# A change to a kernel

A Trainium2 kernel in raw Bass. Each change is traced through the code before it is run; then its result is given, and at the end why.

## The inputs

From the reference program:

~~~python
kernel_name = 'mk_metaformer_d2_conv_nhwc256_r4_8f92ba'
~~~

The reference program's inputs, by name, type and shape:

~~~text
x: float32 [4, 16, 16, 64]
L0_conv_Wq: float32 [64, 64]
L0_conv_Wk: float32 [64, 64]
L0_conv_Wv: float32 [64, 64]
L0_conv_w_lr: float32 [64]
L0_conv_w_forget: float32 [64]
L0_conv_w_eta: float32 [64]
L0_conv_w1_0: float32 [64, 128]
L0_conv_w2_0: float32 [128, 64]
L0_conv_w1_1: float32 [64, 128]
L0_conv_w2_1: float32 [128, 64]
L0_ffn_Wr: float32 [64, 8]
L0_ffn_br: float32 [8]
L0_ffn_ln_g: float32 [8, 64]
L0_ffn_ln_b: float32 [8, 64]
L0_ffn_W1: float32 [8, 64, 256]
L0_ffn_b1: float32 [8, 256]
L0_ffn_W2: float32 [8, 256, 64]
L0_ffn_b2: float32 [8, 64]
L1_conv_w1: float32 [1, 1, 64, 16]
L1_conv_b1: float32 [1, 1, 1, 16]
L1_conv_w2: float32 [3, 3, 64, 16]
L1_conv_b2: float32 [1, 1, 1, 16]
L1_conv_w3: float32 [1, 1, 64, 1]
L1_conv_b3: float32 [1, 1, 1, 1]
L1_ffn_U_i: float32 [64, 64]
L1_ffn_V_i: float32 [64, 64]
L1_ffn_b_i: float32 [64]
L1_ffn_U_f: float32 [64, 64]
L1_ffn_V_f: float32 [64, 64]
L1_ffn_b_f: float32 [64]
L1_ffn_U_c: float32 [64, 64]
L1_ffn_V_c: float32 [64, 64]
L1_ffn_b_c: float32 [64]
L1_ffn_U_o: float32 [64, 64]
L1_ffn_V_o: float32 [64, 64]
L1_ffn_b_o: float32 [64]
~~~

## The kernel

This version passes the check below. Parts that the changes do not touch are left out, as marked.

~~~python
from contextlib import ExitStack
import concourse.bass as bass
from concourse import mybir
import numpy as np
F32 = mybir.dt.float32
ALU = mybir.AluOpType
ACT = mybir.ActivationFunctionType
AX = mybir.AxisListType.X
B, T, C, D = 4, 16, 16, 64
DE = 128
NTOK = B * T * C
NT = NTOK // 128
E, H, HC = 8, 256, 2
W = 16
S = W * W
PADW = W + 2
KAPPA = 0.044715
RT2PI = float(np.sqrt(2.0 / np.pi))
LSTM_UN = 32
FILL, FILL_N = 4, 512
LEAD = 6
AFTER = (8, 14, 10, 4, 0, 20, 4, 28)
BUSY = (10, 4, 4, 2, 2, 0, 5, 5, 4, 0, 4, 2)
MEM_UN = 4
TP = T + MEM_UN
def wide(ap, n):
    return bass.AP(ap.tensor, ap.offset, [*ap.ap, [0, n]])
def mid(ap, n):
    return bass.AP(ap.tensor, ap.offset, [ap.ap[0], [0, n], *ap.ap[1:]])
def build(nc, i_, out):
    with ExitStack() as ctx:
        def sb(name, shape):
            return ctx.enter_context(nc.sbuf_tensor(name, shape, F32))
        names = {}
        def sem(name):
            if name not in names:
                names[name] = ctx.enter_context(nc.semaphore(name))
            return names[name]
        bk = ctx.enter_context(nc.psum_tensor("bk", [128, 8, 512], F32))
        ident = sb("ident", [128, 128])
        wqkv = sb("wqkv", [128, 3 * D])
        wgate = sb("wgate", [128, 3])
# ... lines 43 to 58 left out
        b3 = sb("b3", [128, 1])
        lu = sb("lu", [D + 1, 3, D])
        lv = sb("lv", [D, 3, D])
        notfirst = sb("notfirst", [128, NT * E])
# ... lines 63 to 80 left out
        KK = sb("KK", [128, NT, 2 * D])
        QV = sb("QV", [128, NT, 2 * D])
# ... lines 83 to 89 left out
        mem = sb("mem", [128, 5 * B * 2 * DE])
        def part(base, n, k):
            return mem[:, base:base + n * k].rearrange("p (n k) -> p n k", n=n)
        WB = B * 2 * DE
        P = part(0, B, 2 * DE)
        M = part(WB, B, 2 * DE)
        Me = part(2 * WB, B, 2 * DE)
        Pf = part(3 * WB, B, 2 * DE)
        Q = part(4 * WB, B, 2 * DE)
        w21T = sb("w21T", [128, B, DE])
# ... lines 100 to 119 left out
        FW = sb("FW", [128, 2 * DE])
# ... lines 121 to 123 left out
        XT = KK
        x2A = sb("x2A", [128, NTOK])
        t1T = sb("t1T", [128, NTOK])
        L = sb("L", [128, NT, E])
# ... lines 128 to 140 left out
        yT = [sb(f"yT{n}", [128, NTOK // 2]) for n in range(2)]
        fold = sb("fold", [128, D])
        pick3 = sb("pick3", [128, E])
        halves = QV[:, :, :].rearrange("p n c -> p (n c)")
        W3 = halves[:, 0:NTOK // 2].bitcast(mybir.dt.bfloat16)
        sel = halves[:, NTOK // 2:NTOK].bitcast(mybir.dt.bfloat16)
        rest = KK[:, :, :].rearrange("p n c -> p (n c)")
        c1a = sb("c1a", [D + 1, D + 1])
        c1b = sb("c1b", [D + 1, D + 1])
        xcT = x2A[0:D + 1]
        img = [sb(f"img{n}", [128, PADW, PADW]) for n in range(2)]
        zim = [sb(f"zim{n}", [128, PADW, PADW]) for n in range(2)]
        rz = [sb(f"rz{n}", [128, S]) for n in range(2)]
        sc0 = sb("sc0", [128, NT, D + 1])
        b3n = sb("b3n", [128, 1])
        A3 = part(3 * WB - NT * D, NT, D)
        scanned = part(3 * WB, NT, D + 1)
        prod = part(4 * WB, NT, D + 1)
        t3T = part(0, S + 2 * LSTM_UN, B)[0:D + 1]
        hring = sb("hring", [D + 1, LSTM_UN, B])
        hist = part((S + 2 * LSTM_UN) * B, S + LSTM_UN, B)[0:D]
        lvh = sb("lvh", [D + 1, 3, D])
        gp = sb("gp", [D, B, 3])
        og = sb("og", [D, B])
        cs = [sb(f"cs{n}", [D, B, 3]) for n in range(2)]
        warm = sb("warm", [1, 2])
        idle = ctx.enter_context(nc.sbuf_tensor("idle", [128, 128 + FILL_N], mybir.dt.bfloat16))
        def inner(t):
            return t[:, 1:1 + W, 1:1 + W]
        block = ctx.enter_context(nc.Block())
        @block.sync
        def _(sp):
            sp.dma_start(xs[:, :, :], i_["x"]).then_inc(sem("ld_x"), 16)
            for dst, key, s in ((ident[:, :], "ident", "ld_id"), (wqkv[:, :], "wqkv", "ld_a"), (wgate[:, :], "wgate", "ld_a"),
                                (gaff[:, :], "gaff", "ld_g"), (gsel[:, :, :], "gsel", "ld_g"), (memw[:, :], "memw", "ld_m"),
                                (lng[:, :], "lng", "ld_w1"), (lnb[:, :], "lnb", "ld_w1"), (w1[:, :, :], "w1", "ld_w1"),
                                (w2[:, :, :, :], "w2", "ld_w2"), (b2[:, :], "b2", "ld_w2"),
                                (wr[D:128, :], "wr", "ld_r"), (br[:, :], "br", "ld_r"), (notfirst[:, :], "notfirst", "ld_r"),
                                (c1p[:, :, :], "c1p", "ld_c1"), (c1last[:, :], "c1last", "ld_c1"),
                                (w3[:, :], "w3", "ld_3"), (b3[:, :], "b3", "ld_3"), (cb2[:, :], "cb2", "ld_3"),
                                (lu[:, :, :], "lu", "ld_l"), (lv[:, :, :], "lv", "ld_l"),
                                (cw[:, :, :, :], "cw", "ld_cw")):
                sp.dma_start(dst, i_[key]).then_inc(sem(s), 16)
            sp.wait_ge(sem("x_done"), 1)
            sp.dma_start(out, xs[:, :, :]).then_inc(sem("stored"), 16)
            sp.wait_ge(sem("stored"), 16)
        @block.gpsimd
        def _(pool):
            nc.gpsimd.memset(idle[:, :], 0.0)
            nc.gpsimd.memset(xnT[:, :], 0.0).then_inc(sem("idle"), 1)
            for t in (*kcur, h1T, dT, dh1T):
                nc.gpsimd.memset(t[:, :, :], 0.0)
            nc.gpsimd.memset(M[:, :, :], 0.0)
            nc.gpsimd.memset(gates[:, :, :, :], 0.0)
            nc.gpsimd.memset(lrtok[:, :], 0.0)
            nc.gpsimd.memset(kk[:, :, S:], 0.0)
            nc.gpsimd.memset(vT[:, :, S:], 0.0)
            nc.gpsimd.memset(sc0[:, :, :], 0.0)
            nc.gpsimd.memset(gp[:, :, :], 0.0)
            for t in (*img, *zim):
                nc.gpsimd.memset(t[:, :, :], 0.0)
            nc.gpsimd.memset(qq[:, :], 0.0)
            nc.gpsimd.memset(warm[:, :], 0.0).then_inc(sem("cleared"), 1)
            def prefetch(t, n):
                nc.gpsimd.tensor_copy(kcur[n][:, :, 0:C], kview(kk, t))
                nc.gpsimd.tensor_copy(vcur[n][:, :, :], kview(vT, t))
                nc.gpsimd.tensor_copy(gcur[n][:, :, :], gates[:, :, :, bass.ds(t, 1)].rearrange("p g b o -> p g (b o)"))
                nc.gpsimd.tensor_copy(lrcur[n][:, :], lrtok[:, bass.ds(t, 1)]).then_inc(sem("pre"), 1)
            def kview(tile, t, lo=0):
                return tile[lo:128, :, bass.ds(t * C, C)]
            pool.wait_ge(sem("cleared"), 1)
            pool.wait_ge(sem("gates"), 5)
            pool.wait_ge(sem("kkT_a"), 2)
            pool.wait_ge(sem("kkT_v"), 2)
            prefetch(0, 0)
            with nc.gpsimd.Fori(0, T, MEM_UN) as i:
                for u in range(MEM_UN):
                    t = i + u
                    n = u % 2
                    pool.wait_ge(sem("pre"), t + 1)
                    pool.wait_ge(sem("m_new"), t + 1)
                    nc.gpsimd.tensor_tensor(Me[:, :, :], M[:, :, :], wide(gcur[n][:, 0, :], 2 * DE), ALU.mult)
                    nc.gpsimd.tensor_tensor(Pf[:, :, :], P[:, :, :], wide(gcur[n][:, 1, :], 2 * DE),
                                            ALU.mult).then_inc(sem("decayed"), 1)
                    pool.wait_ge(sem("decayed"), t + 1)
                    nc.gpsimd.tensor_tensor(Q[:, :, :], Pf[:, :, :], Me[:, :, :], ALU.add).then_inc(sem("Q"), 1)
                    prefetch(t + 1, 1 - n)
            pool.wait_ge(sem("pre"), T + 1)
            nc.gpsimd.memset(h1F[0:D, :], 0.0).then_inc(sem("h1F_zeros"), 1)
            nc.gpsimd.memset(w1g[:, :, :], 0.0)
            nc.gpsimd.memset(x2A[:, :], 0.0).then_inc(sem("zeros"), 1)
            pool.wait_ge(sem("zeros"), 1)
            pool.wait_ge(sem("ld_w1"), 48)
            nc.gpsimd.tensor_tensor(w1g[0:D, :, :], w1[0:D, :, :], wide(lng[:, :], H), ALU.mult).then_inc(sem("w1g"), 1)
            pool.wait_ge(sem("f_y"), 2)
            pool.wait_ge(sem("w1g"), 1)
            nc.gpsimd.memset(W3, 0.0).then_inc(sem("zeros3"), 1)
            HU = LSTM_UN // 2
            nc.gpsimd.memset(hring[:, :, :], 0.0).then_inc(sem("h_saved"), HU + 1)
            with nc.gpsimd.Fori(0, S, LSTM_UN) as i:
                for u in (0, HU):
                    pool.wait_ge(sem("h_new"), i + (u + HU + 1))
                    nc.gpsimd.tensor_copy(hist[:, bass.ds(i + u, HU), :], hring[0:D, u:u + HU, :]).then_inc(sem("h_saved"), HU)
        @block.tensor
        def _(pe):
            up = ident[64:128, 64:128]
            def busy(count, bank):
                for _ in range(count):
                    nc.tensor.matmul(bk[:, bank, 0:512], idle[:, 0:128], idle[:, 128:128 + 512], start=True, stop=True)
            def keep_busy(place, bank):
                for _ in range(BUSY[place]):
                    nc.tensor.matmul(bk[:, bank, 0:256], idle[:, 0:128], idle[:, 128:128 + 256], start=True, stop=True)
            pe.wait_ge(sem("idle"), 1)
            busy(AFTER[2], 7)
            pe.wait_ge(sem("ld_id"), 16)
            pe.wait_ge(sem("ln"), 1)
            for n in range(NT):
                ins = nc.tensor.transpose(bk[0:D, n // 4, (n % 4) * 128:(n % 4 + 1) * 128], xn[:, n, :], ident[:, :])
                if n % 4 == 3:
                    ins.then_inc(sem("xnT_ps"), 1)
            pe.wait_ge(sem("ld_a"), 32)
# ... lines 262 to 272 left out
            for n in range(NT):
                ins = nc.tensor.transpose(bk[:, n // 4, (n % 4) * 128:(n % 4 + 1) * 128], KK[:, n, :], ident[:, :])
            ins.then_inc(sem("kkT_ps"), 1)
            pe.wait_ge(sem("QV"), 2)
            for n in range(NT):
                ins = nc.tensor.transpose(bk[:, 4 + n // 4, (n % 4) * 128:(n % 4 + 1) * 128], QV[:, n, :], ident[:, :])
            ins.then_inc(sem("qvT_ps"), 1)
            pe.wait_ge(sem("ld_g"), 32)
# ... lines 281 to 285 left out
            pe.wait_ge(sem("ps_clear"), 1)
            with nc.tensor.Fori(0, T, MEM_UN) as i:
                for u in range(MEM_UN):
                    t1 = i + (u + 1)
# ... lines 290 to 298 left out
                    nc.tensor.transpose(bk[:, 2, 448:448 + D], kc[0:D, :, :].rearrange("p b c -> p (b c)"),
                                        ident[0:D, 0:D]).then_inc(sem("ktok_ps"), 1)
                    keep_busy(1, 0)
                    pe.wait_ge(sem("g0tok"), t1)
                    nc.tensor.transpose(bk[:, 0, 0:128], g0tok[:, :], ident[:, :]).then_inc(sem("g0T_ps"), 1)
                    for b in range(B):
                        ins = nc.tensor.transpose(bk[:, 3, 256 + b * D:256 + (b + 1) * D], P[D:128, b, 0:DE], up)
# ... lines 306 to 314 left out
                    for b in range(B):
                        ins = nc.tensor.transpose(bk[0:D, 4, b * DE:(b + 1) * DE], P[:, b, DE + D:2 * DE], ident[:, :])
                    ins.then_inc(sem("w21T_ps"), 1)
                    keep_busy(3, 7)
# ... lines 319 to 328 left out
                    pe.wait_ge(sem("g1tok"), t1)
                    nc.tensor.transpose(bk[:, 1, 128:256], g1tok[:, :], ident[:, :]).then_inc(sem("g1T_ps"), 1)
                    for b in range(B):
                        ins = nc.tensor.transpose(bk[0:D, 6, b * DE:(b + 1) * DE], P[:, b, DE:DE + D], ident[:, :])
# ... lines 333 to 353 left out
                    def grad21(b):
                        r = slice(32 * b, 32 * b + C)
                        nc.tensor.matmul(bk[:, 4 + b, 192:256], g1tok[r, :], dtok[r, :], start=True, stop=True)
                    grad21(0)
                    pe.wait_ge(sem("da1tok"), t1)
                    nc.tensor.transpose(bk[:, 1, 256:384], da1tok[:, :], ident[:, :]).then_inc(sem("da1T_ps"), 1)
                    grad21(1)
                    grad21(2)
# ... lines 362 to 441 left out
            def up_proj(g):
                for c in range(HC):
                    k = g * HC + c
                    if k >= 4:
                        pe.wait_ge(sem("hT"), k - 3)
                    nc.tensor.matmul(bk[:, 4 + k % 4, :], w1g[:, g % E, c * 128:(c + 1) * 128],
                                     x2A[:, g // E * 512:(g // E + 1) * 512], start=True, stop=True).then_inc(sem("hid_ps"), 1)
            def spread(g):
                if g >= 2:
                    pe.wait_ge(sem("hw"), g - 1)
                nc.tensor.matmul(bk[:, g % 2, :], sel[:, g % E * 128:(g % E + 1) * 128], W3[:, g // E * 512:(g // E + 1) * 512],
                                 start=True, stop=True).then_inc(sem("spread"), 1)
            def down_proj(g):
                hf, e = g // E, g % E
                if e == 0:
                    nc.tensor.matmul(bk[0:D, 2 + hf, :], b2[:, :], W8T[:, hf * 512:(hf + 1) * 512], start=True, stop=False,
                                     skip_group_check=True)
                pe.wait_ge(sem("hw"), g + 1)
                for c in range(HC):
                    ins = nc.tensor.matmul(bk[c * D:(c + 1) * D, 2 + hf, :], w2[:, e, c, :], hT[:, e, c, :],
                                           start=(e == 0 and c == 1), stop=(e == E - 1), skip_group_check=True)
                ins.then_inc(sem("down"), 1)
            def back(hf):
                pe.wait_ge(sem("yT"), hf + 1)
                for j in range(4):
                    ins = nc.tensor.matmul(bk[:, 2 + hf, j * D:(j + 1) * D], yT[hf][:, j * 128:(j + 1) * 128], fold[:, :],
                                           start=True, stop=True)
                ins.then_inc(sem("back"), 1)
# ... lines 470 to 473 left out
            for n in range(NT):
                ins = nc.tensor.transpose(bk[0:E, n // 4, (n % 4) * 128:(n % 4 + 1) * 128], W8[:, n, :], ident[:, :])
            ins.then_inc(sem("W8T_ps"), 1)
            for g in range(3, LEAD):
# ... lines 478 to 494 left out
            for n in range(NT):
                ins = nc.tensor.transpose(bk[0:D, 4 + n // 4, (n % 4) * 128:(n % 4 + 1) * 128], xn[:, n, :], ident[:, :])
                if n % 4 == 3:
                    ins.then_inc(sem("xcT_ps"), 1)
            pe.wait_ge(sem("xcT"), 2)
            for g in range(2):
# ... lines 501 to 503 left out
                ins.then_inc(sem("c1out"), 1)
            def taps(bank, kind, src, first, last):
                for k in range(9):
                    ins = nc.tensor.matmul(bk[:, bank, 0:S], cw[:, kind, k, :], src[:, k // 3:k // 3 + W, k % 3:k % 3 + W],
                                           start=(first and k == 0), stop=(last and k == 8), skip_group_check=True)
                return ins
            busy(AFTER[6], 0)
            pe.wait_ge(sem("ld_cw"), 16)
            pe.wait_ge(sem("img"), 2)
            taps(0, 0, img[0], True, False)
            taps(0, 1, img[1], False, True).then_inc(sem("z_ps"), 1)
            taps(1, 3, img[1], True, False)
            pe.wait_ge(sem("z"), 1)
            taps(0, 2, zim[0], False, True).then_inc(sem("z_ps"), 1)
            pe.wait_ge(sem("z"), 2)
            taps(1, 4, zim[0], False, True).then_inc(sem("z_ps"), 1)
            pe.wait_ge(sem("z"), 3)
            taps(1, 5, zim[1], False, True).then_inc(sem("z_ps"), 1)
            for g in range(2):
                pe.wait_ge(sem("rz"), g + 1)
                for c in range(2):
                    ins = nc.tensor.transpose(bk[:, 2 + g, c * 128:(c + 1) * 128], rz[g][:, c * 128:(c + 1) * 128], ident[:, :])
                ins.then_inc(sem("A3_ps"), 1)
            busy(AFTER[7], 0)
            pe.wait_ge(sem("ln"), 3)
            for n in range(NT):
                ins = nc.tensor.transpose(bk[0:D, 4 + n // 4, (n % 4) * 128:(n % 4 + 1) * 128], xn[:, n, :], ident[:, :])
                if n % 4 == 3:
                    ins.then_inc(sem("t3T_ps"), 1)
            pe.wait_ge(sem("ld_l"), 32)
            pe.wait_ge(sem("t3T"), 3)
            HU = LSTM_UN // 2
            def inputs_part(par, t):
                for g in range(3):
                    nc.tensor.matmul(bk[0:D, 3 * par + g, 0:HU * B], lu[:, g, :], t3T[:, bass.ds(t, HU), :] if not isinstance(t, int)
                                     else t3T[:, t:t + HU, :], start=True, stop=False, skip_group_check=True)
            inputs_part(0, 0)
            pe.wait_ge(sem("h_saved"), HU + 1)
            with nc.tensor.Fori(0, S, LSTM_UN) as i:
                for u in range(LSTM_UN):
                    for _ in range(FILL):
                        nc.tensor.matmul(bk[:, 7, 0:FILL_N], idle[:, 0:128], idle[:, 128:128 + FILL_N], start=True, stop=True)
                    pe.wait_ge(sem("h_new"), i + (u + 1))
                    for g in range(3):
                        nc.tensor.matmul(bk[0:D, 3 * (u // HU) + g, (u % HU) * B:(u % HU + 1) * B], lvh[:, g, :],
                                         hring[:, (u - 1) % LSTM_UN, :], start=False, stop=True,
                                         skip_group_check=True).then_inc(sem(f"gate{g}_ps"), 1)
                    if u == 1:
                        inputs_part(1, i + HU)
                    if u == HU + 1:
                        inputs_part(0, i + 2 * HU)
            pe.wait_ge(sem("h_saved"), S + HU + 1)
            for n in range(NT):
                b, c = n // 2, n % 2
                ins = nc.tensor.transpose(bk[:, 7, n * D:(n + 1) * D], hist[:, c * 128:(c + 1) * 128, b], ident[0:D, 0:D])
            ins.then_inc(sem("hs_ps"), 1)
        @block.scalar
        def _(act):
            def table(f):
                nc.scalar.activation(warm[:, 0:1], warm[:, 1:2], f)
            def root(n):
                act.wait_ge(sem("var"), n)
                nc.scalar.activation(sd[:, :], rs[:, :], ACT.Sqrt).then_inc(sem("std"), 1)
            act.wait_ge(sem("cleared"), 1)
            table(ACT.Sqrt)
            root(1)
            for n in range(2):
                act.wait_ge(sem("xnT_ps"), n + 1)
                nc.scalar.copy(xnT[0:D, n * 512:(n + 1) * 512], bk[0:D, n, :]).then_inc(sem("xnT"), 1)
            act.wait_ge(sem("qkv_ps"), 4)
            qkv = bk[:, 4:8, 0:384].rearrange("p k (n c) -> p k n c", n=2)
            nc.scalar.activation(qksq[:, :, :].rearrange("p (k n) c -> p k n c", n=2), qkv[:, :, :, 0:2 * D],
                                 ACT.Square).then_inc(sem("qksq"), 1)
# ... lines 577 to 580 left out
            for n in range(2):
                act.wait_ge(sem("glog"), n + 1)
                nc.scalar.activation(gS[:, n * 512:(n + 1) * 512], bk[0:3, 2 + n, :], ACT.Tanh, scale=0.5).then_inc(sem("gS"), 1)
            act.wait_ge(sem("kkT_ps"), 1)
            nc.scalar.copy(kk[:, 0:2, 0:S], bk[:, 0, :].rearrange("p (b s) -> p b s", b=2)).then_inc(sem("kkT_a"), 1)
# ... lines 586 to 588 left out
            def tokens(t):
                return t.rearrange("p (b c) -> p b c", b=B)[:, :, 0:C]
            with nc.scalar.Fori(0, T, MEM_UN) as i:
                for u in range(MEM_UN):
                    t1 = i + (u + 1)
# ... lines 594 to 597 left out
                    act.wait_ge(sem("ktok_ps"), t1)
                    nc.scalar.activation(ktok[:, :], bk[:, 2, 448:448 + D], ACT.Copy, scale=lr).then_inc(sem("ktok"), 1)
                    act.wait_ge(sem("g0T_ps"), t1)
                    nc.scalar.copy(g0T[:, :, :], tokens(bk[:, 0, 0:128])).then_inc(sem("g0T"), 1)
                    act.wait_ge(sem("w11T_ps"), t1)
                    nc.scalar.copy(w11T[:, :, :].rearrange("p b e -> p (b e)"), bk[:, 3, 256:512]).then_inc(sem("w11T"), 1)
                    act.wait_ge(sem("a0u"), t1)
                    nc.scalar.activation(a0t[:, :], a0u[:, :], ACT.Tanh, scale=RT2PI * KAPPA).then_inc(sem("a0t"), 1)
                    act.wait_ge(sem("a0t"), t1)
                    nc.scalar.activation(a0s[:, :], a0t[:, :], ACT.Square).then_inc(sem("a0tq"), 1)
# ... lines 608 to 614 left out
                    act.wait_ge(sem("h1tok_ps"), t1)
                    nc.scalar.activation(h1tok[:, :], bk[:, 0, 128:128 + D], ACT.Copy, scale=lr).then_inc(sem("h1tok"), 1)
                    act.wait_ge(sem("a1u"), t1)
                    nc.scalar.activation(a1t[:, :], a1u[:, :], ACT.Tanh, scale=RT2PI * KAPPA).then_inc(sem("a1t"), 1)
                    act.wait_ge(sem("a1t"), t1)
                    nc.scalar.activation(a1s[:, :], a1t[:, :], ACT.Square).then_inc(sem("a1tq"), 1)
                    act.wait_ge(sem("w20T_ps"), t1)
                    nc.scalar.mul(w20T[64:128, :, :].rearrange("p b e -> p (b e)"), bk[0:D, 6, :], 0.5).then_inc(sem("w20T"), 1)
                    act.wait_ge(sem("dtok_ps"), t1)
                    nc.scalar.activation(dtok[:, :], bk[:, 0, 192:192 + D], ACT.Copy, scale=lr).then_inc(sem("dtok"), 1)
                    act.wait_ge(sem("da1T_ps"), t1)
                    nc.scalar.copy(da1T[:, :, :], tokens(bk[:, 1, 256:384])).then_inc(sem("da1T"), 1)
                    act.wait_ge(sem("dh1tok_ps"), t1)
                    nc.scalar.activation(dh1tok[:, :], bk[:, 0, 256:256 + D], ACT.Copy, scale=lr).then_inc(sem("dh1tok"), 1)
            for n in range(2):
                act.wait_ge(sem("f_a0"), n + 1)
# ... lines 631 to 648 left out
            def gelus(g):
                if g >= E:
                    act.wait_ge(sem("down"), g - E + 1)
                for c in range(HC):
                    act.wait_ge(sem("hid_ps"), g * HC + c + 1)
                    nc.scalar.activation(hT[:, g % E, c, :], bk[:, 4 + (g * HC + c) % 4, :], ACT.Gelu).then_inc(sem("hT"), 1)
            act.wait_ge(sem("md"), 1)
            nc.scalar.activation(p1[:, :], md[:, :], ACT.Tanh, scale=0.5).then_inc(sem("p12"), 1)
            for g in range(3):
                gelus(g)
# ... lines 659 to 661 left out
            for g in range(3, 2 * E):
                gelus(g)
            table(ACT.Sqrt)
            root(4)
            for n in range(2):
                act.wait_ge(sem("xcT_ps"), n + 1)
                nc.scalar.copy(xcT[0:D, n * 512:(n + 1) * 512], bk[0:D, 4 + n, :]).then_inc(sem("xcT"), 1)
            for g in range(2):
                act.wait_ge(sem("c1out"), g + 1)
                nc.scalar.activation(inner(img[g]), bk[:, 2 + g, 0:S].rearrange("p (y x) -> p y x", x=W), ACT.Relu).then_inc(sem("img"), 1)
            act.wait_ge(sem("ld_3"), 48)
            act.wait_ge(sem("z"), 2)
            nc.scalar.activation(rz[0][:, :], bk[:, 0, 0:S], ACT.Relu, bias=cb2[:, 0:1]).then_inc(sem("rz"), 1)
            act.wait_ge(sem("z_ps"), 4)
            nc.scalar.activation(rz[1][:, :], bk[:, 1, 0:S], ACT.Relu, bias=cb2[:, 0:1]).then_inc(sem("rz"), 1)
            root(5)
            table(ACT.Tanh)
            act.wait_ge(sem("rec_init"), 1)
            HU = LSTM_UN // 2
            with nc.scalar.Fori(0, S, LSTM_UN) as i:
                for u in range(LSTM_UN):
                    t1 = i + (u + 1)
                    cols = slice((u % HU) * B, (u % HU + 1) * B)
                    bank = 3 * (u // HU)
                    act.wait_ge(sem("gate0_ps"), t1)
                    nc.scalar.activation(gp[:, :, 0:2], wide(bk[0:D, bank, cols], 2), ACT.Tanh)
                    act.wait_ge(sem("gate1_ps"), t1)
                    nc.scalar.activation(bk[0:D, 6, 1:3 * B:3], bk[0:D, bank + 1, cols], ACT.Tanh, scale=0.5).then_inc(sem("in_gate"), 1)
                    act.wait_ge(sem("gate2_ps"), t1)
                    nc.scalar.activation(og[:, :], bk[0:D, bank + 2, cols], ACT.Tanh, scale=0.5)
                    act.wait_ge(sem("c_new"), t1)
                    nc.scalar.activation(bk[0:D, 6, 16:16 + B], cs[u % 2][:, :, 2], ACT.Tanh, scale=0.5).then_inc(sem("tanh_c"), 1)
        @block.vector
        def _(dve):
            links, norms = [0], [0]
            def link(ins):
                links[0] += 1
                ins.then_inc(sem("dve"), 1)
                dve.wait_ge(sem("dve"), links[0])
            def newton(y, v, tmp):
                link(nc.vector.tensor_tensor(tmp, y, y, ALU.mult))
                link(nc.vector.scalar_tensor_tensor(tmp, tmp, -0.5, v, ALU.mult, ALU.mult))
                link(nc.vector.scalar_tensor_tensor(y, tmp, 1.5, y, ALU.add, ALU.mult))
            def rstd():
                norms[0] += 1
                dve.wait_ge(sem("std"), norms[0])
                link(nc.vector.reciprocal(sd[:, :], sd[:, :]))
                newton(sd[:, :], rs[:, :], nt[:, 0:NT])
            def norm(src, dst, eps, signal):
                for n in range(NT):
# ... lines 712 to 716 left out
                nc.vector.tensor_scalar(rs[:, :], mv[:, :, 1], eps, None, ALU.add).then_inc(sem("var"), 1)
                nc.vector.tensor_tensor(xc[:, :, :], src, wide(mv[:, :, 0], D), ALU.subtract)
                rstd()
                ins = nc.vector.tensor_tensor(dst, xc[:, :, :], wide(sd[:, :], D), ALU.mult)
                if signal:
                    ins.then_inc(sem(signal), 1)
                return ins
            dve.wait_ge(sem("ld_x"), 16)
            norm(xs[:, :, :], xn[:, :, :], 1e-6, "ln")
# ... lines 726 to 734 left out
            def unit(dst, a):
                return nc.vector.tensor_tensor(dst.rearrange("p (k n) c -> p k n c", n=2), qkv[:, :, :, a * D:(a + 1) * D],
                                               wide(qkr[:, :, a].rearrange("p (k n) -> p k n", n=2), D), ALU.mult)
            unit(KK[:, :, 0:D], 1)
            unit(KK[:, :, D:2 * D], 1).then_inc(sem("KK"), 1)
# ... lines 740 to 753 left out
            for b in range(B):
                r = slice(32 * b, 32 * b + 32)
                nc.vector.tensor_copy(lrtok[r, 0:T], gates[r, 2, b, 0:T]).then_inc(sem("gates"), 1)
            dve.wait_ge(sem("kkT_a"), 2)
            nc.vector.memset(bk[:, 1:4:2, 0:DE], 0.0)
            nc.vector.memset(bk[:, 2, 2 * C * B:512 - D], 0.0).then_inc(sem("ps_clear"), 1)
            nc.vector.memset(og[:, :], 0.0).then_inc(sem("p2_new"), 1)
            nc.vector.memset(a0x[:, :], 0.0).then_inc(sem("m_new"), 1)
            with nc.vector.Fori(0, T, MEM_UN) as i:
                for u in range(MEM_UN):
                    t1 = i + (u + 1)
# ... lines 765 to 823 left out
            rstd()
            nc.vector.tensor_tensor(XT[:, :, 0:D], XT[:, :, D:2 * D], wide(sd[:, :], D), ALU.mult).then_inc(sem("XT"), 1)
            for n in range(2):
                dve.wait_ge(sem("XT_ps"), n + 1)
# ... lines 828 to 830 left out
            def first_max(src, m, pick):
                link(nc.vector.tensor_reduce(m[:, :], src[:, :, :], AX, ALU.max))
                link(nc.vector.tensor_tensor(eq[:, :, :], src[:, :, :], wide(m[:, :], E), ALU.is_equal))
                flat = "p n e -> p (n e)"
                link(nc.vector.tensor_tensor_scan(cum[:, :, :].rearrange(flat), notfirst[:, :], eq[:, :, :].rearrange(flat),
                                                  0.0, ALU.mult, ALU.add))
                link(nc.vector.scalar_tensor_tensor(pick[:, :, :], cum[:, :, :], 1.0, eq[:, :, :], ALU.is_equal, ALU.mult))
# ... lines 838 to 843 left out
            link(nc.vector.tensor_scalar(p1[:, :], p1[:, :], 0.5, 0.5, ALU.mult, ALU.add))
            link(nc.vector.tensor_tensor(pick1[:, :, :], pick1[:, :, :], wide(p1[:, :], E), ALU.mult))
            link(nc.vector.tensor_tensor(pick2[:, :, :], pick2[:, :, :], wide(p2[:, :], E), ALU.mult))
            nc.vector.tensor_tensor(W8[:, :, :], pick1[:, :, :], pick2[:, :, :], ALU.add).then_inc(sem("W8"), 1)
            nc.vector.tensor_tensor(fold[:, :], ident[:, 0:D], ident[:, D:2 * D], ALU.add)
            link(nc.vector.tensor_tensor(pick3[:, :], ident[:, 0:E], ident[:, 32:32 + E], ALU.add))
            link(nc.vector.tensor_tensor(pick3[:, :], pick3[:, :], ident[:, 64:64 + E], ALU.add))
            nc.vector.tensor_copy(sel.rearrange("p (e m) -> p e m", e=E), wide(pick3[:, :], 128)).then_inc(sem("sel"), 1)
            nc.vector.memset(t3T[D:D + 1, :, :], 1.0).then_inc(sem("t3T"), 1)
            dve.wait_ge(sem("ld_l"), 32)
            nc.vector.memset(lvh[D:D + 1, :, :], 0.0)
            nc.vector.tensor_scalar(lvh[0:D, :, :], lv[:, :, :], 0.5, None, ALU.mult)
            dve.wait_ge(sem("ld_3"), 48)
            nc.vector.tensor_scalar(b3n[:, :], b3[:, :], -1.0, None, ALU.mult)
            dve.wait_ge(sem("zeros3"), 1)
            def split(n):
                cols = slice(n * 512, (n + 1) * 512)
                dve.wait_ge(sem("W8T"), n + 1)
                link(nc.vector.tensor_copy(W3[0:E, cols], W8T[:, cols]))
                link(nc.vector.tensor_tensor(rest[32:32 + E, cols], W8T[:, cols], W3[0:E, cols], ALU.subtract))
                link(nc.vector.tensor_copy(W3[32:32 + E, cols], rest[32:32 + E, cols]))
                nc.vector.tensor_tensor(W3[64:64 + E, cols], rest[32:32 + E, cols], W3[32:32 + E, cols],
                                        ALU.subtract).then_inc(sem("W3"), 1)
            split(0)
            def add_back(hf):
                dve.wait_ge(sem("back"), hf + 1)
                link(nc.vector.tensor_tensor(xs[:, 4 * hf:4 * hf + 4, :], xs[:, 4 * hf:4 * hf + 4, :],
                                             bk[:, 2 + hf, 0:4 * D].rearrange("p (n d) -> p n d", n=4), ALU.add))
# ... lines 872 to 886 left out
            nc.vector.tensor_tensor(xs[:, :, :], xs[:, :, :], xn[:, :, :], ALU.add)
            for k, (need, bank) in enumerate(((1, 0), (2, 0), (3, 1))):
                dve.wait_ge(sem("z_ps"), need)
                nc.vector.tensor_scalar(inner(zim[bank]), bk[:, bank, 0:S].rearrange("p (y x) -> p y x", x=W), cb2[:, 0:1], None,
                                        ALU.add).then_inc(sem("z"), 1)
            for g in range(2):
                dve.wait_ge(sem("A3_ps"), g + 1)
                for c in range(2):
                    ins = nc.vector.tensor_copy(A3[:, c::2, 32 * g:32 * g + 32],
                                                bk[:, 2 + g, c * 128:(c + 1) * 128].rearrange("p (q o) -> p q o", q=B))
                link(ins)
            link(nc.vector.tensor_tensor(prod[:, :, 1:D + 1], A3[:, :, :], mid(w3[:, :], NT), ALU.mult))
            link(nc.vector.tensor_reduce(st[:, :], prod[:, :, 1:D + 1], AX, ALU.add))
            link(nc.vector.tensor_scalar(prod[:, :, 0:1], wide(st[:, :], 1), -1.0, b3n[:, 0:1], ALU.mult, ALU.add))
            link(nc.vector.tensor_tensor_scan(scanned[:, :, :].rearrange("p n d -> p (n d)"), sc0[:, :, :].rearrange("p n d -> p (n d)"),
                                              prod[:, :, :].rearrange("p n d -> p (n d)"), 0.0, ALU.mult, ALU.subtract))
            link(nc.vector.tensor_tensor(xs[:, :, :], xs[:, :, :], scanned[:, :, 0:D], ALU.add))
            norm(xs[:, :, :], xn[:, :, :], 1e-5, "ln")
            for n in range(2):
                dve.wait_ge(sem("t3T_ps"), n + 1)
                for c in range(2):
                    ins = nc.vector.tensor_copy(
                        t3T[0:D, c * 128:(c + 1) * 128, 2 * n:2 * n + 2].rearrange("p s b -> p b s"),
                        bk[0:D, 4 + n, :].rearrange("p (b c s) -> p b c s", b=2, c=2)[:, :, c, :])
                ins.then_inc(sem("t3T"), 1)
            link(nc.vector.memset(bk[0:D, 6, 0:32], 0.0))
            nc.vector.memset(bk[0:D, 6, 2:3 * B:3], 1.0).then_inc(sem("rec_init"), 1)
            nc.vector.memset(og[:, :], 0.0).then_inc(sem("h_new"), 1)
            HU = LSTM_UN // 2
            flat3 = "p b k -> p (b k)"
            with nc.vector.Fori(0, S, LSTM_UN) as i:
                for u in range(LSTM_UN):
                    t1 = i + (u + 1)
                    c_t = cs[u % 2]
                    if u % HU == 0:
                        dve.wait_ge(sem("h_saved"), i + (u + 1))
                    dve.wait_ge(sem("in_gate"), t1)
                    nc.vector.tensor_tensor_scan(c_t[:, :, :].rearrange(flat3), bk[0:D, 6, 0:3 * B], gp[:, :, :].rearrange(flat3),
                                                 0.0, ALU.mult, ALU.add).then_inc(sem("c_new"), 1)
                    dve.wait_ge(sem("tanh_c"), t1)
                    nc.vector.scalar_tensor_tensor(hring[0:D, u, :], og[:, :], 1.0, bk[0:D, 6, 16:16 + B],
                                                   ALU.add, ALU.mult).then_inc(sem("h_new"), 1)
                    dve.wait_ge(sem("h_new"), i + (u + 2))
                    nc.vector.scalar_tensor_tensor(gp[:, :, 2], hring[0:D, u, :], 0.5, c_t[:, :, 2], ALU.mult, ALU.mult).then_inc(sem("hc"), 1)
                    dve.wait_ge(sem("hc"), t1)
            dve.wait_ge(sem("hs_ps"), 1)
            nc.vector.scalar_tensor_tensor(xs[:, :, :], bk[:, 7, :].rearrange("p (n d) -> p n d", n=NT), 0.5, xs[:, :, :],
                                           ALU.mult, ALU.add).then_inc(sem("x_done"), 1)
def layouts(a):
    f = np.float32
    x = np.asarray(a["x"], f)
    o = {"x": np.ascontiguousarray(x.reshape(NT, 128, D).transpose(1, 0, 2))}
    o["ident"] = np.eye(128, dtype=f)
    pad = ((0, 128 - D), (0, 0))
    o["wqkv"] = np.pad(np.concatenate([a["L0_conv_Wq"], a["L0_conv_Wk"], a["L0_conv_Wv"]], axis=1), pad)
    o["wgate"] = np.pad(np.stack([a["L0_conv_w_eta"], a["L0_conv_w_forget"], a["L0_conv_w_lr"]], axis=1), pad)
    lr = -0.1 * 2.0 / (C * D)
    o["gaff"] = np.array([[0.5 / C, 0.5], [-0.5 / C, 0.5], [lr * 0.5 / C, lr * 0.5]], f)
    o["gsel"] = np.repeat(np.eye(3, dtype=f)[:, :, None], 128, axis=2)
    o["memw"] = np.concatenate([np.concatenate([a["L0_conv_w1_0"], a["L0_conv_w1_1"]], axis=0),
                                a["L0_conv_w2_0"], a["L0_conv_w2_1"]], axis=1)
    o["wr"] = np.asarray(a["L0_ffn_Wr"])
    o["br"] = np.repeat(np.asarray(a["L0_ffn_br"])[None, :], 128, axis=0)
# ... lines 950 to 979 left out
    o["cb2"] = np.tile(np.asarray(a["L1_conv_b2"]).reshape(16), 8)[:, None]
    o["w3"] = np.repeat(np.asarray(a["L1_conv_w3"]).reshape(1, D), 128, axis=0)
    o["b3"] = np.repeat(np.asarray(a["L1_conv_b3"]).reshape(1, 1), 128, axis=0)
    o["lu"] = np.stack([np.concatenate([a["L1_ffn_U_" + g], np.asarray(a["L1_ffn_b_" + g])[None]], axis=0) for g in "cio"], axis=1)
    o["lv"] = np.stack([np.asarray(a["L1_ffn_V_" + g]) for g in "cio"], axis=1)
    return {k: np.ascontiguousarray(v) for k, v in o.items()}
def kernel(**inputs):
    import concourse.bacc as _bacc
    from concourse.bass_utils import run_bass_kernel_spmd as _run
    nc = _bacc.Bacc("TRN2", target_bir_lowering=False, num_devices=1)
    arrays, aps = {}, {}
    for name, v in layouts(inputs).items():
        arrays[f"in_{name}"] = v
        aps[name] = nc.dram_tensor(f"in_{name}", v.shape, mybir.dt.from_np(v.dtype), kind="ExternalInput").ap()
    out = nc.dram_tensor("out", (128, NT, D), F32, kind="ExternalOutput").ap()
    build(nc, aps, out)
    r = _run(nc, [arrays], core_ids=[0])
    got = r.results[0]["out"]
    return np.ascontiguousarray(got.transpose(1, 0, 2)).reshape(B, T, C, D)
~~~

## The check

Each version is built for the chip and then run in the instruction-level simulator with its race detector on. The run must end, and the outputs must be finite and agree with the reference within bounds. A version can fail by a data race, a semaphore race, a deadlock, NaN or inf, wrong values, a read of memory that it has not written, or a refusal by the build. The simulator fills memory that was never written with NaN and refuses most reads of bytes that still belong to an earlier tile.

## Change 1, to the kernel above

~~~diff
--- before.py
+++ after.py
@@ -16,8 +16,8 @@
 PADW = W + 2
 KAPPA = 0.044715
 RT2PI = float(np.sqrt(2.0 / np.pi))
-LSTM_UN = 32
-FILL, FILL_N = 4, 512
+CH = 16
+FILL, FILL_N = 3, 512
 LEAD = 6
 AFTER = (8, 14, 10, 4, 0, 20, 4, 28)
 BUSY = (10, 4, 4, 2, 2, 0, 5, 5, 4, 0, 4, 2)
@@ -156,13 +156,12 @@
         A3 = part(3 * WB - NT * D, NT, D)
         scanned = part(3 * WB, NT, D + 1)
         prod = part(4 * WB, NT, D + 1)
-        t3T = part(0, S + 2 * LSTM_UN, B)[0:D + 1]
-        hring = sb("hring", [D + 1, LSTM_UN, B])
-        hist = part((S + 2 * LSTM_UN) * B, S + LSTM_UN, B)[0:D]
+        t3T = part(0, S, B)[0:D + 1]
+        hist = part(S * B, S + 1, B)[0:D + 1]
         lvh = sb("lvh", [D + 1, 3, D])
         gp = sb("gp", [D, B, 3])
         og = sb("og", [D, B])
-        cs = [sb(f"cs{n}", [D, B, 3]) for n in range(2)]
+        cs = bk[0:D, 4, 0:6 * B].rearrange("p (n b k) -> p n b k", n=2, b=B)
         warm = sb("warm", [1, 2])
         idle = ctx.enter_context(nc.sbuf_tensor("idle", [128, 128 + FILL_N], mybir.dt.bfloat16))
         def inner(t):
@@ -235,12 +234,7 @@
             pool.wait_ge(sem("f_y"), 2)
             pool.wait_ge(sem("w1g"), 1)
             nc.gpsimd.memset(W3, 0.0).then_inc(sem("zeros3"), 1)
-            HU = LSTM_UN // 2
-            nc.gpsimd.memset(hring[:, :, :], 0.0).then_inc(sem("h_saved"), HU + 1)
-            with nc.gpsimd.Fori(0, S, LSTM_UN) as i:
-                for u in (0, HU):
-                    pool.wait_ge(sem("h_new"), i + (u + HU + 1))
-                    nc.gpsimd.tensor_copy(hist[:, bass.ds(i + u, HU), :], hring[0:D, u:u + HU, :]).then_inc(sem("h_saved"), HU)
+            nc.gpsimd.memset(hist[:, :, :], 0.0).then_inc(sem("h_zeros"), 1)
         @block.tensor
         def _(pe):
             up = ident[64:128, 64:128]
@@ -532,30 +526,34 @@
                     ins.then_inc(sem("t3T_ps"), 1)
             pe.wait_ge(sem("ld_l"), 32)
             pe.wait_ge(sem("t3T"), 3)
-            HU = LSTM_UN // 2
-            def inputs_part(par, t):
-                for g in range(3):
-                    nc.tensor.matmul(bk[0:D, 3 * par + g, 0:HU * B], lu[:, g, :], t3T[:, bass.ds(t, HU), :] if not isinstance(t, int)
-                                     else t3T[:, t:t + HU, :], start=True, stop=False, skip_group_check=True)
-            inputs_part(0, 0)
-            pe.wait_ge(sem("h_saved"), HU + 1)
-            with nc.tensor.Fori(0, S, LSTM_UN) as i:
-                for u in range(LSTM_UN):
-                    for _ in range(FILL):
-                        nc.tensor.matmul(bk[:, 7, 0:FILL_N], idle[:, 0:128], idle[:, 128:128 + FILL_N], start=True, stop=True)
-                    pe.wait_ge(sem("h_new"), i + (u + 1))
-                    for g in range(3):
-                        nc.tensor.matmul(bk[0:D, 3 * (u // HU) + g, (u % HU) * B:(u % HU + 1) * B], lvh[:, g, :],
-                                         hring[:, (u - 1) % LSTM_UN, :], start=False, stop=True,
-                                         skip_group_check=True).then_inc(sem(f"gate{g}_ps"), 1)
-                    if u == 1:
-                        inputs_part(1, i + HU)
-                    if u == HU + 1:
-                        inputs_part(0, i + 2 * HU)
-            pe.wait_ge(sem("h_saved"), S + HU + 1)
+            gate_at = ((0, 0), (0, D), (1, 0))
+            def inputs_part(chunk, g):
+                k, row = gate_at[g]
+                nc.tensor.matmul(bk[row:row + D, 2 * (chunk % 2) + k, 0:CH * B], lu[:, g, :], t3T[:, chunk * CH:(chunk + 1) * CH, :],
+                                 start=True, stop=False, skip_group_check=True)
+            def recurrent(s, g):
+                k, row = gate_at[g]
+                c = s % CH * B
+                return nc.tensor.matmul(bk[row:row + D, 2 * (s // CH % 2) + k, c:c + B], lvh[:, g, :], hist[:, s, :],
+                                        start=False, stop=True, skip_group_check=True)
+            for g in range(3):
+                inputs_part(0, g)
+            pe.wait_ge(sem("h_zeros"), 1)
+            for s in range(S):
+                pe.wait_ge(sem("h_new"), s + 1)
+                recurrent(s, 0)
+                recurrent(s, 1).then_inc(sem("gates_ig"), 1)
+                recurrent(s, 2).then_inc(sem("gate_o"), 1)
+                fills = FILL
+                if 2 <= s % CH < 5 and s // CH + 1 < S // CH:
+                    inputs_part(s // CH + 1, s % CH - 2)
+                    fills -= 1
+                for _ in range(fills if s + 1 < S else 0):
+                    nc.tensor.matmul(bk[0:D, 5, 0:FILL_N], idle[:, 0:D], idle[:, 128:128 + FILL_N], start=True, stop=True)
+            pe.wait_ge(sem("h_new"), S + 1)
             for n in range(NT):
                 b, c = n // 2, n % 2
-                ins = nc.tensor.transpose(bk[:, 7, n * D:(n + 1) * D], hist[:, c * 128:(c + 1) * 128, b], ident[0:D, 0:D])
+                ins = nc.tensor.transpose(bk[:, 7, n * D:(n + 1) * D], hist[0:D, 1 + c * 128:1 + (c + 1) * 128, b], ident[0:D, 0:D])
             ins.then_inc(sem("hs_ps"), 1)
         @block.scalar
         def _(act):
@@ -677,20 +675,16 @@
             root(5)
             table(ACT.Tanh)
             act.wait_ge(sem("rec_init"), 1)
-            HU = LSTM_UN // 2
-            with nc.scalar.Fori(0, S, LSTM_UN) as i:
-                for u in range(LSTM_UN):
-                    t1 = i + (u + 1)
-                    cols = slice((u % HU) * B, (u % HU + 1) * B)
-                    bank = 3 * (u // HU)
-                    act.wait_ge(sem("gate0_ps"), t1)
-                    nc.scalar.activation(gp[:, :, 0:2], wide(bk[0:D, bank, cols], 2), ACT.Tanh)
-                    act.wait_ge(sem("gate1_ps"), t1)
-                    nc.scalar.activation(bk[0:D, 6, 1:3 * B:3], bk[0:D, bank + 1, cols], ACT.Tanh, scale=0.5).then_inc(sem("in_gate"), 1)
-                    act.wait_ge(sem("gate2_ps"), t1)
-                    nc.scalar.activation(og[:, :], bk[0:D, bank + 2, cols], ACT.Tanh, scale=0.5)
-                    act.wait_ge(sem("c_new"), t1)
-                    nc.scalar.activation(bk[0:D, 6, 16:16 + B], cs[u % 2][:, :, 2], ACT.Tanh, scale=0.5).then_inc(sem("tanh_c"), 1)
+            for s in range(S):
+                cols = slice(s % CH * B, (s % CH + 1) * B)
+                bank = 2 * (s // CH % 2)
+                act.wait_ge(sem("gates_ig"), s + 1)
+                nc.scalar.activation(gp[:, :, 0:2], wide(bk[0:D, bank, cols], 2), ACT.Tanh)
+                nc.scalar.activation(bk[0:D, 6, 1:3 * B:3], bk[D:2 * D, bank, cols], ACT.Tanh, scale=0.5).then_inc(sem("in_gate"), 1)
+                act.wait_ge(sem("gate_o"), s + 1)
+                nc.scalar.activation(og[:, :], bk[0:D, bank + 1, cols], ACT.Tanh, scale=0.5)
+                act.wait_ge(sem("c_new"), s + 1)
+                nc.scalar.activation(bk[0:D, 6, 16:16 + B], cs[:, s % 2, :, 2], ACT.Tanh, scale=0.5).then_inc(sem("tanh_c"), 1)
         @block.vector
         def _(dve):
             links, norms = [0], [0]
@@ -912,23 +906,21 @@
             link(nc.vector.memset(bk[0:D, 6, 0:32], 0.0))
             nc.vector.memset(bk[0:D, 6, 2:3 * B:3], 1.0).then_inc(sem("rec_init"), 1)
             nc.vector.memset(og[:, :], 0.0).then_inc(sem("h_new"), 1)
-            HU = LSTM_UN // 2
             flat3 = "p b k -> p (b k)"
-            with nc.vector.Fori(0, S, LSTM_UN) as i:
-                for u in range(LSTM_UN):
-                    t1 = i + (u + 1)
-                    c_t = cs[u % 2]
-                    if u % HU == 0:
-                        dve.wait_ge(sem("h_saved"), i + (u + 1))
-                    dve.wait_ge(sem("in_gate"), t1)
-                    nc.vector.tensor_tensor_scan(c_t[:, :, :].rearrange(flat3), bk[0:D, 6, 0:3 * B], gp[:, :, :].rearrange(flat3),
-                                                 0.0, ALU.mult, ALU.add).then_inc(sem("c_new"), 1)
-                    dve.wait_ge(sem("tanh_c"), t1)
-                    nc.vector.scalar_tensor_tensor(hring[0:D, u, :], og[:, :], 1.0, bk[0:D, 6, 16:16 + B],
-                                                   ALU.add, ALU.mult).then_inc(sem("h_new"), 1)
-                    dve.wait_ge(sem("h_new"), i + (u + 2))
-                    nc.vector.scalar_tensor_tensor(gp[:, :, 2], hring[0:D, u, :], 0.5, c_t[:, :, 2], ALU.mult, ALU.mult).then_inc(sem("hc"), 1)
-                    dve.wait_ge(sem("hc"), t1)
+            for s in range(S):
+                c_t = cs[:, s % 2, :, :]
+                dve.wait_ge(sem("in_gate"), s + 1)
+                if s:
+                    dve.wait_ge(sem("hc"), s)
+                nc.vector.tensor_tensor_scan(c_t.rearrange(flat3), bk[0:D, 6, 0:3 * B], gp[:, :, :].rearrange(flat3),
+                                             0.0, ALU.mult, ALU.add).then_inc(sem("c_new"), 1)
+                dve.wait_ge(sem("tanh_c"), s + 1)
+                nc.vector.scalar_tensor_tensor(hist[0:D, s + 1, :], og[:, :], 1.0, bk[0:D, 6, 16:16 + B],
+                                               ALU.add, ALU.mult).then_inc(sem("h_new"), 1)
+                if s + 1 < S:
+                    dve.wait_ge(sem("h_new"), s + 2)
+                    nc.vector.scalar_tensor_tensor(gp[:, :, 2], hist[0:D, s + 1, :], 0.5, c_t[:, :, 2], ALU.mult,
+                                                   ALU.mult).then_inc(sem("hc"), 1)
             dve.wait_ge(sem("hs_ps"), 1)
             nc.vector.scalar_tensor_tensor(xs[:, :, :], bk[:, 7, :].rearrange("p (n d) -> p n d", n=NT), 0.5, xs[:, :, :],
                                            ALU.mult, ALU.add).then_inc(sem("x_done"), 1)
~~~

### Trace

1. Hunks in order.
- Constants: `LSTM_UN` goes, `CH = 16`, `FILL` 4 to 3.
- Buffers: `t3T` becomes `mem` columns 0..1023. `hist` becomes columns 1024..2051 on 65 partitions. `hring` goes. `cs` moves from SBUF to PSUM bank 4, columns 0..23, partitions 0..63.
- GpSimd: the save loop and `h_saved` go; one memset of `hist` raises `h_zeros`.
- TensorE: unrolled over S=256; gates in banks 0..3 with gate 1 on partitions 64..127; new `gates_ig`, `gate_o`; fills to bank 5; final transposes read `hist[0:D, 1+...]`.
- ScalarE: unrolled; reads the new gate places and `cs` from PSUM.
- VectorE: unrolled; the scan writes `cs` in PSUM; h goes straight to `hist[s+1]`; the `hc` wait moves before the scan.

2. Aliasing in `mem`. WB = 1024. `P` is 0..1023, `M` 1024..2047, `Me` 2048..3071. `A3` starts at 3072-512 = 2560, `scanned` at 3072, `prod` at 4096. `hist` ends at 2051, clear of `A3`, but it covers `M` and four columns of `Me`. Is the memset ordered after their last use? It sits behind `pool.wait_ge(sem("pre"), T + 1)` and `pool.wait_ge(sem("f_y"), 2)`. The GpSimd writes of `Me` completed under the `decayed` waits. The last GpSimd read of `Me` raises `Q`, whose consumer and the VectorE writes of `M` are in left-out lines. The `f_y` increments are also left out, so this order cannot be traced fully; no printed line shows a fault.

3. `hist` before first read. TensorE waits `h_zeros` >= 1 before `recurrent(0, 0)` reads `hist[:, 0, :]`, 65 partitions, all zeroed. Row 64 stays zero and `lvh[D:D + 1]` is memset 0. VectorE's first write, `hist[0:D, 1, :]`, follows `tanh_c` 1, which follows `c_new`, `in_gate`, `gates_ig` and so `h_zeros`. The chain orders the write after the memset.

4. `t3T` bounds. Chunk 15 reads rows 240..255. `inputs_part(s // CH + 1, ...)` is guarded by `s // CH + 1 < S // CH`, so the largest chunk is 15. Row 64 is the memset of 1.0, now over S rows. `t3T` >= 3 counts that memset plus two copies, as the wait expects.

5. Semaphore counts. `h_new`: 1 from the `og` memset, +1 per step, final 257. TensorE step s waits s+1: s=0 needs 1, s=100 needs 101 (hist[100] written by VectorE step 99), final wait 257 is met. `gates_ig`, `gate_o`, `in_gate`, `c_new`, `tanh_c` rise once per step and are awaited at s+1. `hc` rises for s=0..254 to 255; step 255 waits 255. Each count has one incrementing engine, so no ambiguous wait appears, and no cycle was found.

6. Written-bits. Chunk 0: g=0 in bank 0 partitions 0..63, g=1 in bank 0 partitions 64..127, g=2 in bank 1. Does the second `start=True` in bank 0 clear the first group? The Trainium skill, "PSUM — Partial Sum Buffer", says a first matmul clears bits only over the quadrants it writes, and that groups in different quadrants of a bank are independent. Quadrants 0-1 and 2-3 are separate, so the recurrent matmuls accumulate onto columns 0..63 as intended. Chunk 1 goes to banks 2/3 at s=2,3,4; chunk 2 returns to banks 0/1 at s=18..20.

7. Reuse of banks 0/1 at s=18. The last ScalarE reads were at step 15. TensorE has waited `h_new` >= 19, which follows `tanh_c` 18, issued after those reads on ScalarE's queue. Within a step, `recurrent(s, 2)` writes bank+1 while ScalarE reads bank after `gates_ig`: different banks. The `gp` and `og` activations carry no increment and lean on the next ScalarE increment; this structure is kept from before and its standing is left open.

8. Bank 5 fills. The previous user is the VectorE copy out of `bk[0:D, 4 + n, :]`, n=1, which raises `t3T`; TensorE waits 3 first. Nothing else touches bank 5. Output 64 x 512 fp32 fits one bank.

9. Bank 4, engines. VectorE step s writes slot s%2 (columns 0..11 or 12..23) and raises `c_new`; ScalarE reads it and raises `tanh_c`; VectorE then reads `c_t[:, :, 2]` after `tanh_c`. ScalarE's next read waits `c_new` s+2, raised by a scan that waited `hc` s+1. The accesses alternate under semaphores, with no bank overlap in time. The first write follows the earlier copies out of bank 4 through the `link` wait on the bank 6 memset.

10. Operand legality on VectorE. The scan reads `bk[0:D, 6, 0:3 * B]` (PSUM) and `gp` (SBUF), output fp32 PSUM. The h update reads `og` (SBUF) and bank 6 (PSUM). The `gp[:, :, 2]` update reads `hist` (SBUF) and `c_t` (PSUM). The same skill page allows one tensor input from PSUM per VectorE instruction and 4-byte writes; each of the three meets that. `c_t.rearrange("p b k -> p (b k)")` merges strides 3 and 1, contiguous 12 columns.

11. Partition shift on ScalarE. `activation(bk[0:D, 6, 1:3 * B:3], bk[D:2 * D, bank, cols], ...)` reads partitions 64..127 and writes 0..63. Both starts are multiples of 32 with 64 partitions. The kernel's `nc.scalar.mul(w20T[64:128...], bk[0:D, 6, :], 0.5)` shifts the other way into SBUF; for PSUM to PSUM the Trainium skill does not say. The matmul output at partition 64 with 64 columns starts on a permitted column tile, with K=65 from partition 0.

12. Moved `hc` wait. Before, VectorE waited `hc` at the end of the step. Now the scan of step s waits `hc` s, covering its read of `gp[:, :, 2]`. ScalarE's write of `gp[:, :, 0:2]` at step s+1 follows `gates_ig` s+2, hence `h_new` s+2, after scan s; it may overlap the write of `gp[:, :, 2]` but on disjoint elements, which was already possible since ScalarE never waited on `hc`. ScalarE's write of bank 6 at s+1 follows `h_new` s+2, after VectorE's bank 6 read.

13. Values. Step s reads `hist[s]`, the h of step s-1, as `hring[(u - 1) % LSTM_UN]` did. Output rows 1..256 hold steps 0..255, matching the `1 + c * 128` offset; last index 256 of 257. Gate order c, i, o and the scales are unchanged. Bank 7 is now free of fills; the transposes wait `h_new` 257.

14. Weighing. No certain fault was found. Remaining risks, in order met: a build refusal of the PSUM scan output or the partition-shifted activation; a race report on the `hist` memset against `M`/`Me` through left-out lines; the long unrolled streams. The riskiest new access is `cs` in bank 4 shared by two engines, closed by `dve.wait_ge(sem("hc"), s)` with `c_new` and `tanh_c`. The forecast is a pass.

Verdict before the run: it passes the check (chance of passing: 70 in 100).

### Result

The version passed the check.

## Why change 1 passed

A near version failed with a data race:

~~~text
PsumBankConflict: PSUM bank conflict (core 0): Activation WRITE(bk) and the earlier DVE READ(bk) both use PSUM bank 6, partitions 0-31, and nothing orders them: the earlier instruction is DVE instruction #482 and engine Activation is only synchronized with DVE instructions through #481.
[cut]
~~~

From that version to this one:

~~~diff
--- before.py
+++ after.py
@@ -162,5 +162,5 @@
         gp = sb("gp", [D, B, 3])
         og = sb("og", [D, B])
-        cs = bk[0:D, 6, 32:32 + 6 * B].rearrange("p (n b k) -> p n b k", n=2, b=B)
+        cs = bk[0:D, 4, 0:6 * B].rearrange("p (n b k) -> p n b k", n=2, b=B)
         warm = sb("warm", [1, 2])
         idle = ctx.enter_context(nc.sbuf_tensor("idle", [128, 128 + FILL_N], mybir.dt.bfloat16))
@@ -904,5 +904,5 @@
                         bk[0:D, 4 + n, :].rearrange("p (b c s) -> p b c s", b=2, c=2)[:, :, c, :])
                 ins.then_inc(sem("t3T"), 1)
-            link(nc.vector.memset(bk[0:D, 6, 0:64], 0.0))
+            link(nc.vector.memset(bk[0:D, 6, 0:32], 0.0))
             nc.vector.memset(bk[0:D, 6, 2:3 * B:3], 1.0).then_inc(sem("rec_init"), 1)
             nc.vector.memset(og[:, :], 0.0).then_inc(sem("h_new"), 1)
~~~

The most exposed place is the cell state `cs`, moved into PSUM. At the end of step s VectorE reads it in `scalar_tensor_tensor(gp[:, :, 2], hist[0:D, s + 1, :], 0.5, c_t[:, :, 2], ...)`, which raises only `hc`. ScalarE never waits on `hc`. Its step s+1 write to `bk[0:D, 6, 1:3 * B:3]` follows `gates_ig` s+2, hence `h_new` s+2, raised by the VectorE instruction just before that read.

The Trainium skill, "PSUM — Partial Sum Buffer", states the rule: two engines must not use one bank and quadrant at once, even on disjoint columns. With `cs = bk[0:D, 6, 32:32 + 6 * B]` that read fell in bank 6. The message fits: Activation WRITE against DVE READ, bank 6, synchronized through #481 but not #482. These are likely the h update and the `gp[:, :, 2]` update; the message names no source lines. Message and skill page agree.

The same read and write stand in the passing version, protected by `cs = bk[0:D, 4, 0:6 * B]`. In the loop ScalarE touches bank 4 only after `act.wait_ge(sem("c_new"), s + 1)`. The scan raising `c_new` waits `hc`, and VectorE's read of `c_t` follows `tanh_c`. Before the change `cs` was in SBUF, where no bank rule applies.

The trace in hindsight. Step 9 decided it, ordering every bank 4 access through `c_new`, `tanh_c` and `hc`. Step 12 checked ScalarE's bank 6 write against `h_new`.

Step 7's "Reuse of banks 0/1 at s=18" and `h_new` >= 19 hold, since chunk 2 is issued where s // 16 = 1 and s % 16 is 2..4, that is s=18..20.

Step 2 rested on left-out lines (`Q` consumers, `M` writes, `f_y`). The run settles for build and simulator the `hist` memset order, the PSUM scan output, step 11's partition shift and step 7's increment-free activations; on the chip these are not run.

To carry over. When a change moves a buffer shared by VectorE and ScalarE from SBUF into PSUM, check each access to it against every other engine's access to the same bank and quadrant, whatever the columns. Include reads issued after the last increment that the other engine waits on.
